# A change to a kernel

A Trainium2 kernel in raw Bass. Each change is traced through the code before it is run; then its result is given, and at the end why.

## The inputs

From the reference program:

~~~python
kernel_name = 'mk_gnn_resnorm_d2_gnn_r8_2a0757'
~~~

The reference program's inputs, by name, type and shape:

~~~text
x: float32 [12500, 128]
src: int32 [200000]
dst: int32 [200000]
edge_attr_128: float32 [200000, 128]
L0_gnn_W_l: float32 [128, 128]
L0_gnn_W_r: float32 [128, 128]
L0_gnn_att: float32 [4, 32]
L0_gnn_bias: float32 [128]
L0_gnn_ln_gamma: float32 [128]
L0_gnn_ln_beta: float32 [128]
L1_gnn_W1: float32 [128, 128]
L1_gnn_b1: float32 [128]
L1_gnn_W2: float32 [128, 128]
L1_gnn_b2: float32 [128]
~~~

## The kernel

This version passes the check below. Parts that the changes do not touch are left out, as marked.

~~~python
from contextlib import ExitStack
import concourse.bass as bass
from concourse import mybir
F32 = mybir.dt.float32
I32 = mybir.dt.int32
ALU = mybir.AluOpType
ACT = mybir.ActivationFunctionType
AX = mybir.AxisListType
P = 128
D = 128
H = 4
C = D // H
T = 8
G = P * T
U = 4
UP = 10
R = 5
HC = C + 1
WC = H * HC + H
NA = 48
DW = D + H
PITCH = 144
# ... lines 23 to 26 left out
LAST = 2
# ... lines 28 to 32 left out
class Group:
# ... lines 34 to 37 left out
    def times(self, a, b=0):
        return a * self.c + b if self.j is None else self.j * (self.u * a) + (a * self.c + b)
    def use(self, a, b, ring=U):
        at = a * (self.c // ring) + b
        return at if self.j is None else self.j * (a * (self.u // ring)) + at
    def at_least(self, n):
        return self.j is not None or self.c >= n
# ... lines 45 to 54 left out
def sweep(eng, groups, step, ends=None, layer=0, back=1):
    def part(tag, j, first, steps, lo, n):
        regs = []
        if ends is not None:
            regs = [eng.alloc_register(f"ends{layer}_{tag}_{k}") for k in range(2 * n)]
            eng.load(regs, ends[0:1, bass.ds(2 * first if j is None else j * (2 * U), 2 * n)])
# ... lines 61 to 67 left out
def walk(eng, tag, groups, step, back, extra=0, wants=()):
    loops = (groups - back) // U
    pool = []
    def part(j, steps, last):
        held, used = [], 0
        for table, width, lag, limit in wants:
            lo, hi = max(steps[0] - lag, 0), min(last - lag, limit)
            n = max(hi - lo, 0) * width
            while len(pool) < used + n:
                pool.append(eng.alloc_register(f"{tag}_{len(pool)}"))
            regs, used = pool[used:used + n], used + n
            if n:
                eng.load(regs, table[0:1, bass.ds(lo * width if j is None else j * (U * width) + lo * width, n)])
# ... lines 81 to 98 left out
class Chain:
# ... lines 100 to 103 left out
    def mark(self, ins):
        self.n += 1
        ins.then_inc(self.sem, 1)
    def link(self, ins):
        self.mark(ins)
        self.eng.wait_ge(self.sem, self.base + self.n)
def build(nc, a, out, edges, groups, blocks):
# ... lines 111 to 116 left out
    with ctx:
# ... lines 118 to 126 left out
        rows = [sb(f"rows{s}", [P, T, PITCH]) for s in range(U)]
        ident = sb("ident", [P, P])
# ... lines 129 to 133 left out
        w1, w2 = sb("w1", [P, D]), sb("w2", [P, D])
# ... lines 135 to 138 left out
        bias, gamma, beta, b2 = (sb(n, [P, D]) for n in ("bias", "gamma", "beta", "b2"))
# ... lines 140 to 177 left out
        ph = [pb(f"ph{s}", [P, T, D]) for s in range(2)]
# ... lines 179 to 192 left out
        lr_bank = [t[:, :, :].rearrange("p t d -> p (t d)").rearrange("p (b k) -> p b k", b=2) for t in ph]
# ... lines 194 to 197 left out
        def S(name):
            if name not in sems:
                sems[name] = nc.alloc_semaphore(name)
            return sems[name]
# ... lines 202 to 218 left out
        row_slots = slots(rows[0]) + slots(rows[1]) + slots(rows[2]) + slots(rows[3])
# ... lines 220 to 232 left out
        with nc.Block() as block:
            @block.sync
            def _(sp):
                for t, n in ((w_lr[:, 0:D], "W_l"), (w_lr[:, DW:DW + D], "W_r")):
                    sp.dma_start(t, a[n]).then_inc(S("products_in"), 16)
                def load(q):
                    if q.at_least(2 * R):
                        sp.wait_ge(S("x_taken"), q.times(1, 1 - 2 * R))
                    s = q.c % (2 * R)
                    sp.dma_start(ring_x[s], x_pair[q.times(1)]).then_inc(S(f"x_in{s}"), 16)
# ... lines 243 to 248 left out
                node_loop(sp, pairs, [(load, 0), (store, 7)])
# ... lines 250 to 256 left out
            def _(pool):
                pool.memset(ident[:, :], 0.0).then_inc(S("ident0"), 1)
                pool.wait_ge(S("ident0"), 1)
                pool.affine_select(out=ident[:, :], in_=ident[:, :], compare_op=ALU.not_equal, fill=1.0,
# ... lines 261 to 270 left out
            def _(pe):
                pe.wait_ge(S("ident_ready"), 1)
                def across(q):
                    pe.wait_ge(S(f"x_in{q.c % (2 * R)}"), q.use(16, 16, 2 * R))
                    if q.at_least(2):
                        pe.wait_ge(S("xT_ready"), q.times(1, -1))
                    for b in range(2):
                        ins = pe.transpose((pT1, pT2)[q.c % 2][:, b * P:(b + 1) * P], ring_x[q.c % (2 * R)][:, b, :],
                                           ident[:, :])
                    ins.then_inc(S("x_taken"), 1)
                def product(q):
                    pe.wait_ge(S("xT_ready"), q.times(1, 1))
                    if not q.at_least(1):
                        pe.wait_ge(S("products_in"), 32)
                        pe.wait_ge(S("linear_ready"), 1)
                    if q.at_least(2):
                        pe.wait_ge(S("xr_ready"), q.times(1, -1))
                        pe.wait_ge(S("self_added"), q.times(1, -1))
                    for b in range(2):
                        ins = pe.matmul(lr_bank[q.c % 2][:, b, 0:DW + D], ring_a[q.c % R][:, b, :], w_lr[:, :],
                                        start=True, stop=True)
                    ins.then_inc(S("lr_ready"), 1)
# ... lines 293 to 296 left out
            def _(act):
# ... lines 298 to 304 left out
                with nc.allow_non_contiguous_dma(reason="one number of each group"):
# ... lines 306 to 319 left out
                def copy_out(q):
                    s = q.c % R
                    act.wait_ge(S("lr_ready"), q.times(1, 1))
                    if q.at_least(R):
# ... lines 324 to 329 left out
                for t, n in ((bias, "bias"), (gamma, "gamma"), (beta, "beta"), (b2, "b2")):
                    act.dma_start(t[:, :], a[n].partition_broadcast(P)).then_inc(S("late_in"), 16)
                for t, n in ((w1, "W1"), (w2, "W2")):
# ... lines 333 to 338 left out
            def _(v):
                done = 0
                def link(ins):
                    nonlocal done
                    done += 1
                    ins.then_inc(S("node_chain"), 1)
# ... lines 345 to 429 left out
        flat_h = [t[:, :, :].rearrange("p t d -> p (t d)") for t in ph]
# ... lines 431 to 440 left out
        def merge_phase(g):
            return 0 if not g.at_least(1) else (g.c - 1) % U + 1
# ... lines 443 to 447 left out
        def left_over(eng, tag, body, left, size, span=None):
            n, n16 = eng.alloc_register(f"{tag}_n"), eng.alloc_register(f"{tag}_n16")
            if span is None:
                span = [eng.alloc_register(f"{tag}_start"), eng.alloc_register(f"{tag}_count")]
                eng.load(span, left)
            eng.reg_mov(n16, 16)
            def one_window():
                body(span[0], lambda: eng.snap(n, min_val=1, max_val=1 << 20), lambda: eng.snap(n16, min_val=1, max_val=1 << 20))
                eng.reg_add(span[0], span[0], size)
                eng.reg_add(n16, n16, 16)
            further_windows(eng, n, span, one_window)
        def add_up(pe, bank, parts):
            for k, part in enumerate(parts):
                ins = pe.matmul(bank, ident[:, :], part, start=(k == 0), stop=(k == len(parts) - 1))
            return ins
        def combine(pe, k):
            return add_up(pe, in_two(sum_bank[k]), [in_two(piece(k, at_x)), two(bias), in_two(piece(k, at_agg)),
# ... lines 465 to 472 left out
        def scaled(act, k, of, bank):
            st = piece(k, at_stat, 24).rearrange("p (b s) -> p b s", b=2)
            for b in range(2):
                ins = act.activation(in_two(of)[:, b, :], in_two(bank)[:, b, :], ACT.Identity,
                                     bias=st[:, b, 10:11], scale=st[:, b, 9:10])
            return ins
        def guess(act, k0, k1, tag, n):
            st = stats_at(k0, k1)
            act.wait_ge(S(f"{tag}_var_eps"), n)
            act.activation(st[:, :, :, 11], st[:, :, :, 8], ACT.Ln).then_inc(S(f"{tag}_log"), 1)
            act.wait_ge(S(f"{tag}_log"), n)
            act.activation(st[:, :, :, 9], st[:, :, :, 11], ACT.Exp, scale=-0.5).then_inc(S(f"{tag}_guess"), 1)
# ... lines 485 to 511 left out
        def stats_of(v, k, bank):
            st = piece(k, at_stat, 24).rearrange("p (b s) -> p b s", b=2)
            for b in range(2):
                ins = v.bn_stats(st[:, b, 0:6], in_two(bank)[:, b, :])
            return ins
        def variances(v, k0, k1, tag, n):
            wait_alone(v, v_waits, S(f"{tag}_stats"), n)
            for k in range(k0, k1):
                st = piece(k, at_stat, 24).rearrange("p (b s) -> p b s", b=2)
                for b in range(2):
                    ins = v.bn_aggr(st[:, b, 6:8], st[:, b, 0:6])
            ins.then_inc(S(f"{tag}_var"), 1)
            st = stats_at(k0, k1)
            v.wait_ge(S(f"{tag}_var"), n)
            v.tensor_scalar(st[:, :, :, 8], st[:, :, :, 7], EPS, None, ALU.add).then_inc(S(f"{tag}_var_eps"), 1)
        def statistics(v, k, bank, tag, n):
            stats_of(v, k, bank).then_inc(S(f"{tag}_stats"), 1)
            variances(v, k, k + 1, tag, n)
        def refine(v, k0, k1, tag, n):
            st = stats_at(k0, k1)
            guess, square = st[:, :, :, 9], st[:, :, :, 11]
# ... lines 533 to 535 left out
            v.scalar_tensor_tensor(square, square, -0.5, st[:, :, :, 8], ALU.mult, ALU.mult).then_inc(S(f"{tag}_error"), 1)
# ... lines 537 to 539 left out
            return v.scalar_tensor_tensor(st[:, :, :, 10], st[:, :, :, 6], -1.0, guess, ALU.mult, ALU.mult)
# ... lines 541 to 554 left out
        with nc.Block() as block:
            @block.sync
            def _(sp):
                base, n, n_more, home = (sp.alloc_register(r) for r in ("sp_base", "sp_n", "sp_n_more", "sp_home"))
# ... lines 559 to 562 left out
                def step(g, near):
                    if g.j is None and g.c >= groups:
                        return
                    if merge_phase(g) == 3:
                        m = merge_of(g)
                        sp.load([home], homes[0:1, bass.ds(m.times(1), 1)])
# ... lines 569 to 585 left out
                last_homes = [sp.alloc_register(f"sp_home{k}") for k in range(LAST)]
                sp.load(last_homes, homes[0:1, spots - LAST:spots])
# ... lines 588 to 594 left out
            def _(pool):
                with pool.Fori(0, groups // U) as j:
                    for s in range(U):
                        wait_alone(pool, pool_waits, S(f"src_in0{s}"), j * 16 + 16)
                        wait_alone(pool, pool_waits, S(f"rows_free0{s}"), j + 1)
                        for t in range(T):
                            pool.indirect_dma_start(rows[s][:, t, 0:DW], None, xl_table[:, :],
# ... lines 602 to 604 left out
            def _(pe):
                n, n_hide, n_in, n_sum, n_win = (pe.alloc_register(r) for r in
# ... lines 607 to 609 left out
                count = lambda r: pe.snap(r, min_val=1, max_val=1 << 20)
# ... lines 611 to 614 left out
                def sources(g):
                    s, h = g.c % U, ph[0]
                    wait_alone(pe, pe_waits, S(f"gathered0{s}"), g.use(16 * T, 16 * T))
                    if g.at_least(1):
                        pe.wait_ge(S("relu_ready"), g.times(2, 0))
                    for t in range(T):
                        pe.matmul(h[:, t, :], rows[s][:, t, 0:D], ident[:, :], start=(t % 4 == 0), stop=False,
                                  is_transpose=True)
                def targets(g, span):
                    s, h = g.c % U, ph[0]
                    def product(xr_of, one_hot, stop):
                        by_tile = one_hot.rearrange("n (t p) -> n t p", t=T)
                        return [pe.matmul(h[:, k:k + 4, :], xr_of[:, :], by_tile[:, k:k + 4, :], start=False, stop=stop)
                                for k in range(0, T, 4)]
                    def further():
                        pe.reg_add(n_hide, n_hide, 1)
                        pe.reg_add(n_in, n_in, 16)
                        wait_alone(pe, pe_waits, S("node_more_made"), count(n_hide))
                        pe.wait_ge(S("xr_more_in"), count(n_in))
                        product(xr_more, node_more, False)[-1].then_inc(S("xr_more_used"), 1)
                        wait_alone(pe, pe_waits, S("xr_more_used"), count(n_hide) + 1)
# ... lines 636 to 639 left out
                    for ins in product(xr_win[s], node_of[g.c % 2][:, :], True):
                        ins.then_inc(S("h_ready"), 1)
                def attend(g):
                    if g.at_least(1):
                        pe.wait_ge(S("logits_made"), g.times(1, 0))
                    out_t = logit_all.rearrange("p (h t) -> p t h", t=T)
                    for t in range(T):
                        if t % 4 == 0:
                            pe.wait_ge(S("relu_ready"), g.times(2, 1 + t // 4))
                        ins = pe.matmul(out_t[:, t, :], relu_h[0][:, t, :], att_heads[:, :], start=(t == 0), stop=(t == T - 1))
                    ins.then_inc(S("products_ready"), 1)
                def turn_pens(g):
                    pe.wait_ge(S("pens_made"), g.times(1, 1))
                    pe.transpose(pens_across[:, 0:P], pen_first[g.c % 2][:, T - 1:T].to_broadcast([P, H]), ident[:, :])
                    return pe.transpose(pens_across[:, P:2 * P], pen_last[g.c % 2][:, 0:1].to_broadcast([P, H]), ident[:, :])
                def sum_up(g, span):
                    w = wmsg[g.c % 2]
                    def visit(k):
                        pe.reg_add(n_win, n_win, 1)
                        for t in range(T):
                            ins = pe.matmul(pA[k][:, 0:WC], edge_of[k][:, t, :], w[:, t, :],
                                            start=(t == 0), stop=(t == T - 1))
                        return ins
                    def further():
                        pe.reg_add(n_sum, n_sum, 1)
                        wait_alone(pe, pe_waits, S("edge_more_made"), count(n_sum))
                        visit(1).then_inc(S("edge_more_used"), 1)
                        wait_alone(pe, pe_waits, S("edge_more_used"), count(n_sum) + 1)
                        pe.sem_inc(S("summed"), 1)
                        wait_alone(pe, pe_waits, S("win_ready"), count(n_win))
                    further_windows(pe, n, span, further)
                    pe.wait_ge(S("edge_of_made"), g.times(1, 1))
                    ins = visit(0)
                    if not (g.j is None and g.c + 2 >= groups):
                        ins = turn_pens(g + 2)
                    ins.then_inc(S("summed"), 1)
                def pick_last(g):
                    wait_alone(pe, pe_waits, S("win_ready"), count(n_win))
# ... lines 678 to 685 left out
                for _ in range(24):
                    pe.matmul(pA[0][:, 0:P], ident[:, :], ident[:, :], start=True, stop=True)
                pe.matmul(pA[1][:, 256:512], ident[:, :], w_lr[:, 0:256], start=True, stop=True)
                def step(g, near):
                    more = not (g.j is None and g.c >= groups)
                    beyond = not (g.j is None and g.c + 1 >= groups)
                    if not g.at_least(1):
# ... lines 693 to 698 left out
                    if more:
                        pe.wait_ge(S("run_ready"), g.times(1, 1))
                        run_h = by_head(run)
                        pe.transpose(pT1[0:H, 0:P], run_h[:, :, T - 1], ident[:, :])
                        pe.transpose(pT1[0:H, P:2 * P], run_h[:, :, 0], ident[:, :]).then_inc(S("ends_across"), 1)
                    if beyond:
                        targets(g + 1, near(g + 1))
                    if more:
                        wait_alone(pe, pe_waits, S("carry_ready"), g.times(1, 1))
                        pe.transpose(back[:, 0:H], carry_f[:, 0:P], ident[0:H, 0:H])
                        pe.transpose(back[:, H:2 * H], carry_b[:, 1:P + 1], ident[0:H, 0:H])\
# ... lines 710 to 712 left out
                    if g.at_least(1):
# ... lines 714 to 716 left out
                    if not g.at_least(1):
                        turn_pens(g + 1).then_inc(S("first_turned"), 1)
                    if g.at_least(1):
# ... lines 720 to 724 left out
            def _(act):
                n, n_win, n_out, node = (act.alloc_register(r) for r in ("act_n", "act_n_win", "act_n_out", "act_node"))
                act.reg_mov(n_win, 0)
                act.reg_mov(n_out, 0)
                count = lambda r: act.snap(r, min_val=1, max_val=1 << 20)
                home = act.alloc_register("act_home")
                act.sem_inc(S("x1_out"), 16)
                act.load([home], homes[0:1, 0:1])
                act.dma_start(e_table.rearrange("(q p b) h -> p q (b h)", p=P, b=2),
                              e_self[:, :, :].rearrange("p (q b) h -> p q (b h)", b=2)).then_inc(S("e_out"), 16)
                def merge_load(m):
                    wait_alone(act, act_waits, S("win_out"), count(n_out) + 16)
                    load_sums(act, home, 0, "m_sums_in")
                def next_home(m):
                    act.load([home], homes[0:1, bass.ds(m.times(1, 1), 1)])
# ... lines 740 to 754 left out
                def relu(g):
                    for half, k in enumerate(range(0, T, 4)):
                        h = ph[0][:, k:k + 4, :]
                        act.wait_ge(S("h_ready"), g.times(2, half + 1))
                        act.activation(relu_h[0][:, k:k + 4, :], h, ACT.Relu, scale=1.0 - GAT_SLOPE)\
# ... lines 760 to 763 left out
                def keep(g, span, between):
                    def visit(k):
                        act.reg_add(n_win, n_win, 1)
                        act.reg_add(n_out, n_out, 16)
                        act.wait_ge(S("summed"), count(n_win))
                        act.wait_ge(S("win_out"), count(n_out))
                        act.activation(win[:, :], pA[k][:, 0:WC], ACT.Copy).then_inc(S("win_ready"), 1)
                        if k == 0 and not (g.j is None and g.c + 2 >= groups):
                            take_pens()
                        if merge_phase(g + 1) == 1:
                            wait_alone(act, act_waits, S("m_sums_in"), merge_of(g + 1).times(16, 16))
                        act.wait_ge(S("win_ready"), count(n_win))
                        at = act.snap(node, min_val=0, max_val=nodes - 1)
                        act.dma_start(bass.AP(sums_table.tensor, at * WC, [[WC, P], [1, WC]]), win[:, :])\
                           .then_inc(S("win_out"), 16)
                    def further():
                        visit(1)
# ... lines 781 to 784 left out
                    visit(0)
# ... lines 786 to 791 left out
                def enlarge(g):
                    act.wait_ge(S(f"near_in0{g.c % U}"), g.use(16, 16))
                    act.activation(dst_big[g.c % 2][:, :], dst_near[g.c % U][:, :], ACT.Copy, scale=BIG).then_inc(S("big_made"), 1)
                def distance(g):
# ... lines 796 to 798 left out
                    if g.at_least(2):
                        act.wait_ge(S("h_ready"), g.times(2, -2))
                    ids = dst_row[s][:, 1:1 + G].rearrange("n (p t) -> n p t", t=T)
                    act.activation(in_tiles(node_of[g.c % 2][:, :]), ids, ACT.Abs, scale=-1.0, bias=first_node[:, s:s + 1])\
                       .then_inc(S("distance_made"), 1)
                def node_one_hot(g):
                    of = node_of[g.c % 2][:, :]
                    act.wait_ge(S("distance_made"), g.times(1, 1))
                    act.activation(of, of, ACT.Relu, scale=-1.0, bias=one[:, :]).then_inc(S("node_of_made"), 1)
                def step(g, near):
                    later = not (g.j is None and g.c + 2 >= groups)
                    if not g.at_least(1):
# ... lines 811 to 834 left out
                    if g.at_least(1):
# ... lines 836 to 847 left out
                last_homes = act_last[:] = [act.alloc_register(f"act_home{k}") for k in range(LAST)]
                act.load(last_homes, homes[0:1, spots - LAST:spots])
                act.reg_add(n_out, n_out, 16)
                wait_alone(act, act_waits, S("win_out"), count(n_out))
# ... lines 852 to 854 left out
            def _(v):
                n, n_hide, n_hide_link, n_sum, n_sum_link = (v.alloc_register(r) for r in (
# ... lines 857 to 859 left out
                count = lambda r: v.snap(r, min_val=1, max_val=1 << 20)
# ... lines 861 to 872 left out
                def further_one_hots(g, span):
                    s = g.c % U
                    first, ids = first_node[:, s:s + 1], dst_row[s][:, 1:1 + G].rearrange("n (p t) -> n p t", t=T)
                    def further():
                        v.reg_add(n_hide, n_hide, 1)
                        wait_alone(v, v_waits, S("node_of_made"), g.times(1, 1))
                        wait_alone(v, v_waits, S("node_more_used"), count(n_hide))
                        v.tensor_scalar(first, first, float(P), None, ALU.add).then_inc(S("more_chain"), 1)
                        v.wait_ge(S("more_chain"), count(n_hide))
                        v.tensor_scalar(in_tiles(node_more), ids, first, None, ALU.is_equal).then_inc(S("node_more_made"), 1)
                        wait_alone(v, v_waits, S("node_more_made"), count(n_hide))
# ... lines 884 to 896 left out
                def maxima(g):
                    soft.at(g.times(SOFT_LINKS))
                    v.wait_ge(S("products_ready"), g.times(1, 1))
                    linear = rows[g.c % U][:, :, D:DW].rearrange("p t h -> p h t")
# ... lines 901 to 906 left out
                def weigh(g):
# ... lines 908 to 910 left out
                    v.tensor_tensor(heads[:, :, :, 0:C], rows[s][:, :, 0:D].rearrange("p t (h c) -> p t h c", h=H),
                                    weights.rearrange("p h t -> p t h").unsqueeze(3).to_broadcast([P, T, H, C]), ALU.mult)\
                     .then_inc(S(f"rows_free0{s}"), 1)
                def carry(g):
                    if g.at_least(1):
# ... lines 916 to 930 left out
                def edge_one_hot(g, span):
# ... lines 932 to 935 left out
                    one_hot = lambda k: v.tensor_tensor(edge_of[k][:, :, :], dst_rel[:, :].unsqueeze(2).to_broadcast([P, T, P]),
                                                        near_row.unsqueeze(1).to_broadcast([P, T, P]), ALU.is_equal)
                    def further():
                        v.reg_add(n_sum, n_sum, 1)
                        wait_alone(v, v_waits, S("edge_more_used"), count(n_sum))
                        one_hot(1).then_inc(S("edge_more_made"), 1)
                        wait_alone(v, v_waits, S("edge_more_made"), count(n_sum))
                        v.tensor_scalar(dst_rel[:, :], dst_rel[:, :], -float(P), None, ALU.add)\
                         .then_inc(S("rel_chain"), 1)
                        wait_alone(v, v_waits, S("rel_chain"), count(n_sum))
                    further_windows(v, n, span, further)
                    one_hot(0).then_inc(S("edge_of_made"), 1)
# ... lines 948 to 989 left out
                def step(g, near):
                    last = g + -1
                    more = not (g.j is None and g.c >= groups)
                    if not g.at_least(1):
# ... lines 994 to 1001 left out
                    if g.at_least(1):
# ... lines 1003 to 1007 left out
                    if g.at_least(1):
# ... lines 1009 to 1033 left out
                for f in range(LAST):
                    v.tensor_tensor(in_two(piece(1 + f, at_norm)), in_two(piece(1 + f, at_x)), two(bias), ALU.add)
# ... lines 1036 to 1046 left out
        with nc.Block() as block:
            @block.tensor
            def _(pe):
# ... lines 1050 to 1054 left out
                left_over(pe, "pe0l", rest_products, homes[:, spots:spots + 2], SPAN)
            @block.scalar
            def _(act):
                span = [act.alloc_register(f"act0l_{n}") for n in ("start", "count")]
                act.load(span, homes[:, spots:spots + 2])
# ... lines 1060 to 1068 left out
                n64 = act.alloc_register("act_n64")
# ... lines 1070 to 1087 left out
                left_over(act, "act0l", rest_scales, homes[:, spots:spots + 2], SPAN, span)
            @block.vector
            def _(v):
                last = Chain(v, S("last_chain"))
                def inverse_root(tag, after):
                    for k, b in last_pieces():
                        ins = v.bn_stats(stat_of(k, b)[:, 0:6], row_of(k, after, b))
                    ins.then_inc(S(f"{tag}_stats"), 1)
                    variances(v, 1, 1 + LAST, tag, 1)
                    st = stats_at(1, 1 + LAST)
                    v.wait_ge(S(f"{tag}_guess"), 1)
                    last.link(v.tensor_tensor(st[:, :, :, 11], st[:, :, :, 9], st[:, :, :, 9], ALU.mult))
                    last.link(v.scalar_tensor_tensor(st[:, :, :, 11], st[:, :, :, 11], -0.5, st[:, :, :, 8], ALU.mult, ALU.mult))
                    last.link(v.scalar_tensor_tensor(st[:, :, :, 9], st[:, :, :, 11], 1.5, st[:, :, :, 9], ALU.add, ALU.mult))
# ... lines 1102 to 1111 left out
                for k, b in last_pieces():
                    ins = v.scalar_tensor_tensor(row_of(k, at_self, b), row_of(k, at_agg, b), stat_of(k, b)[:, 6:7],
                                                 gamma[:, :], ALU.subtract, ALU.mult)
                last.link(ins)
                for k, b in last_pieces():
                    ins = v.scalar_tensor_tensor(row_of(k, at_agg, b), row_of(k, at_self, b), stat_of(k, b)[:, 9:10],
                                                 row_of(k, at_out, b), ALU.mult, ALU.add)
                last.link(ins)
                inverse_root("last_b", at_agg)
                for k, b in last_pieces():
                    ins = v.tensor_scalar(row_of(k, at_out, b), row_of(k, at_agg, b), stat_of(k, b)[:, 6:7],
                                          stat_of(k, b)[:, 9:10], ALU.subtract, ALU.mult)
                    if b == 1:
                        ins.then_inc(S("last_made"), 1)
                def rest_steps(start, n, n16):
                    links = [0]
                    def link(ins):
                        links[0] += 1
                        ins.then_inc(S(f"rest_link{links[0]}"), 1)
# ... lines 1131 to 1133 left out
                    v.sem_inc(S("rest_exp_in"), 1)
                    wait_alone(v, v_waits, S("rest_exp"), n())
                    weights_out(v, 0, 1, link)
                    weighted(v, 0).then_inc(S("rest_agg"), 1)
                    wait_alone(v, v_waits, S("rest_added"), n())
                    statistics(v, 0, sum_bank[0], "rest_a", n())
                    refine(v, 0, 1, "rest_a", n()).then_inc(S("rest_a_offset"), 1)
                    wait_alone(v, v_waits, S("rest_a_normed"), n())
                    by_gamma(v, 0).then_inc(S("rest_gamma"), 1)
                    wait_alone(v, v_waits, S("rest_residual"), n())
                    statistics(v, 0, out_of_bank[0], "rest_b", n())
                    refine(v, 0, 1, "rest_b", n()).then_inc(S("rest_b_offset"), 1)
                left_over(v, "v0l", rest_steps, homes[:, spots:spots + 2], SPAN)
        stat = [sb(f"stat{s}", [P, 2, 12]) for s in range(R)]
        rooms = room
        dst_all = rooms[:, groups * T:2 * groups * T].bitcast(I32).rearrange("p (g t) -> p g t", t=T)
        rel_all = rooms[:, 2 * groups * T:3 * groups * T].rearrange("p (g t) -> p g t", t=T)
        by_tile = [t[:, :].rearrange("p (t n) -> p t n", t=T) for t in node_of]
        edge_buf = [edge_of[0][:, :, :], edge_of[1][:, :, :], by_tile[0], by_tile[1]]
        edge_more, rel_more = prod[:, :, :], dst_rel[:, :]
# ... lines 1154 to 1160 stand in the diff
        windows = groups + EXTRA
        left = starts[:, windows:windows + 2]
        def in_range(g, n):
            return g.j is not None or 0 <= g.c < n
        with nc.Block() as block:
            @block.sync
            def _(sp):
                sp.dma_start(dst_all, bass.AP(a["dst"].tensor, 1, [[T, P], [G, groups], [1, T]])).then_inc(S("dsts_in"), 16)
                def rows_of(start):
                    at = sp.snap(start, min_val=0, max_val=nodes - P)
                    return bass.AP(x1_table.tensor, at * D, [[D, P], [1, D]])
                def load(g, parts=P):
                    s = g.c % U
                    sp.wait_ge(S("neigh_summed"), g.times(1, 1))
                    if g.at_least(BACK):
                        sp.dma_start(src_idx[s][:, :], bass.AP(a["src"].tensor, g.times(G), [[T, P], [1, T]]))\
                          .then_inc(S(f"src_in1{s}"), 16)
                    src = bass.AP(a["edge_attr"].tensor, g.times(G * D), [[T * D, parts], [1, T * D]])
                    sp.dma_start(attr[s][0:parts].rearrange("p t d -> p (t d)"), src).then_inc(S(f"attr_in{s}"), 16)
                def load_window(k, start):
                    wait_alone(sp, sp_waits, S("x1_used"), k.times(1, 1))
                    sp.dma_start(x1_slot[k.c % U], rows_of(start)).then_inc(S(f"x1_in{k.c % U}"), 16)
                def step(g, near):
                    if in_range(g, groups):
                        load(g, P if g.j is not None else min(P, -(-(edges - g.c * G) // T)))
                    if in_range(g + -2, windows):
                        load_window(g + -2, near(0, g + -2)[0])
                walk(sp, "sp1", groups, step, BACK, EXTRA, [(starts, 1, 2, windows)])
                def load_left(start, n, n16):
                    wait_alone(sp, sp_waits, S("left_done"), n())
                    sp.dma_start(x1_slot[0], rows_of(start)).then_inc(S("left_in"), 16)
                left_over(sp, "sp1l", load_left, left, P)
            @block.gpsimd
            def _(pool):
                with pool.Fori(0, groups // U) as j:
                    for s in range(U):
                        wait_alone(pool, pool_waits, S(f"src_in1{s}"), j * 16 + 16)
                        for t in range(T):
                            pool.indirect_dma_start(rows[s][:, t, 0:D], None, x1_table[:, :],
                                                    bass.IndirectOffsetOnAxis(ap=src_idx[s][:, t:t + 1], axis=0))\
                                .then_inc(S(f"gathered1{s}"), 16)
            @block.tensor
            def _(pe):
# ... lines 1204 to 1214 stand in the diff
                def sum_group(g, span):
                    s = g.c % U
# ... lines 1217 to 1233 stand in the diff
                    pe.wait_ge(S("hT_made"), k.times(1, 1))
                    pe.transpose(across_bank, x1_slot[s], ident[:, :]).then_inc(S("x1_across"), 1)
                def up(k):
                    pe.wait_ge(S("hT_made"), k.times(1, 2))
                    pe.wait_ge(S("act_made"), k.times(1, 1))
# ... lines 1239 to 1246 stand in the diff
                            stage(g + -lag)
                    if in_range(g, groups):
                        sum_group(g, near(0, g))
                walk(pe, "pe1", groups, step, BACK, EXTRA, [(spans, 2, 0, groups)])
                def products_left(start, n, n16):
                    wait_alone(pe, pe_waits, S("left_in"), n16())
                    pe.transpose(across_bank, x1_slot[0], ident[:, :]).then_inc(S("left_across"), 1)
# ... lines 1254 to 1265 stand in the diff
                def bias_to(of, ready):
                    act.activation(of, z_bank, ACT.Identity, bias=b1[:, 0:1])
# ... lines 1268 to 1275 stand in the diff
                    bias_to(h_slot[k.c % 2], "z_biased")
                def finish(k, start):
                    st = stat[k.c % 2][:, 0, :]
                    act.wait_ge(S("f_var"), k.times(1, 1))
# ... lines 1280 to 1286 stand in the diff
                def step(g, near):
                    if in_range(g, windows):
                        add_b1(g)
                    if in_range(g + -1, windows):
                        finish(g + -1, near(0, g + -1)[0])
                walk(act, "act1", groups, step, 1, EXTRA, [(starts, 1, 1, windows)])
                wait_alone(act, act_waits, S("rows_out"), 16 * windows + 32)
                act.sem_inc(S("left_done"), 1)
                def finish_left(start, n, n16):
                    st = stat[0][:, 0, :]
                    wait_alone(act, act_waits, S("left_z"), n())
                    bias_to(h_slot[0], "left_zb")
# ... lines 1299 to 1310 stand in the diff
                v.reg_mov(n_sum, 0)
                count = lambda: v.snap(n_sum, min_val=1, max_val=1 << 20)
                v.sem_inc(S("added"), U)
                v.sem_inc(S("hT_made"), 1)
                v.sem_inc(S("act_made"), 1)
                v.tensor_copy(row_bank, node_row[:, :])
                v.wait_ge(S("dsts_in"), 16)
                v.tensor_tensor(rel_all, dst_all, firsts[:, :].unsqueeze(2).to_broadcast([P, groups, T]), ALU.subtract)\
                 .then_inc(S("rel_made"), 1)
                v.wait_ge(S("rel_made"), 1)
                def nodes_from(first):
                    return neigh_t[:, bass.ds(v.snap(first, min_val=0, max_val=nodes - 1), P)]
                def one_hot(of, rel):
                    return v.tensor_tensor(of, rel.unsqueeze(2).to_broadcast([P, T, P]),
                                           row_bank.unsqueeze(1).to_broadcast([P, T, P]), ALU.is_equal)
                def rel_of(g):
                    return rel_all[:, bass.ds(g.times(1), 1), :].rearrange("p g t -> p (g t)")
                def mark(g):
                    v.wait_ge(S("neigh_summed"), g.times(1, 1))
                    one_hot(edge_buf[g.c % U], rel_of(g)).then_inc(S("edge_made"), 1)
                def mark_further(g, span):
                    def further():
# ... lines 1333 to 1335 left out
                        v.wait_ge(S("rel_more"), count())
                        one_hot(edge_more, rel_more).then_inc(S("again_made"), 1)
                        v.wait_ge(S("again_summed"), count())
                        v.tensor_tensor(nodes_from(at), nodes_from(at), more_bank, ALU.add).then_inc(S("more_added"), 1)
                        v.wait_ge(S("more_added"), count())
                    v.tensor_copy(rel_more, rel_of(g)).then_inc(S("rel_copied"), 1)
                    wait_alone(v, v_waits, S("rel_copied"), g.times(1, 1))
                    v.reg_mov(at, span[0])
                    further_windows(v, n, span, further)
                def add(g, span):
                    v.wait_ge(S("neigh_summed"), g.times(1, U + 1))
                    v.tensor_tensor(nodes_from(span[0]), nodes_from(span[0]), banks[g.c % U], ALU.add)\
                     .then_inc(S("added"), 1)
                    v.wait_ge(S("added"), g.times(1, U + 1))
                def hidden(of, start, ready):
                    v.scalar_tensor_tensor(of, across_bank, 2.0, nodes_from(start), ALU.mult, ALU.add).then_inc(S(ready), 1)
                def leaky_of(of, ready):
                    v.scalar_tensor_tensor(of, of, MLP_SLOPE, z_bank, ALU.mult, ALU.max).then_inc(S(ready), 1)
                def h_in(k, start):
                    wait_alone(v, v_waits, S("x1_across"), k.times(1, 1))
                    wait_alone(v, v_waits, S("z_made"), k.times(1, 1))
                    hidden(hT_slot[k.c % 2], start, "hT_made")
                def leaky(k):
                    v.wait_ge(S("z_biased"), k.times(1, 1))
                    leaky_of(h_slot[k.c % 2], "act_made")
# ... lines 1361 to 1367 stand in the diff
                    st = stat[k.c % 2][:, 0, :]
                    v.wait_ge(S("f_std"), k.times(1, 1))
                    v.reciprocal(st[:, 9:10], st[:, 8:9]).then_inc(S("f_recip"), 1)
                    v.wait_ge(S("f_recip"), k.times(1, 1))
                    v.scalar_tensor_tensor(st[:, 10:11], st[:, 6:7], -1.0, st[:, 9:10], ALU.mult, ALU.mult)\
                     .then_inc(S("f_offset"), 1)
                def step(g, near):
                    if in_range(g, groups):
                        mark(g)
                    if in_range(g + -2, windows):
                        leaky(g + -2)
                    if in_range(g + -3, windows):
                        stats(g + -3)
                        invert(g + -3)
                    if in_range(g + -LAG, groups):
                        add(g + -LAG, near(1, g + -LAG))
                    if in_range(g + -1, windows):
                        h_in(g + -1, near(2, g + -1)[0])
                    if in_range(g, groups):
                        mark_further(g, near(0, g))
                walk(v, "v1", groups, step, BACK, EXTRA, [(spans, 2, 0, groups), (spans, 2, LAG, groups), (starts, 1, 1, windows)])
                def steps_left(start, n, n16):
                    st = stat[0][:, 0, :]
                    wait_alone(v, v_waits, S("left_across"), n())
                    hidden(hT_slot[0], start, "left_hT")
# ... lines 1393 to 1399 stand in the diff
                    v.reciprocal(st[:, 9:10], st[:, 8:9]).then_inc(S("left_recip"), 1)
                    wait_alone(v, v_waits, S("left_recip"), n())
                    v.scalar_tensor_tensor(st[:, 10:11], st[:, 6:7], -1.0, st[:, 9:10], ALU.mult, ALU.mult)\
                     .then_inc(S("left_offset"), 1)
                left_over(v, "v1l", steps_left, left, P)
def kernel(**inputs):
    import numpy as np
    import concourse.bacc as bacc
    from concourse.bass_utils import run_bass_kernel_spmd
    x = np.ascontiguousarray(inputs["x"])
    src, dst = np.asarray(inputs["src"]), np.asarray(inputs["dst"])
    n, edges = x.shape[0], src.shape[0]
    blocks = -(-(n + 1) // (2 * UP * P)) * 2 * UP
    groups = -(-edges // (U * G)) * U
    spare = groups * G - edges
    arrays = {
        "x": np.concatenate([x, np.zeros((blocks * P - n, D), x.dtype)]),
        "src": np.concatenate([src, np.zeros(spare, src.dtype)]),
        "dst": np.concatenate([np.full(1, -1, dst.dtype), dst, np.full(spare, blocks * P - 1, dst.dtype),
                               np.full(1, blocks * P, dst.dtype)]),
        "edge_attr": np.ascontiguousarray(inputs["edge_attr_128"]),
        "att": np.ascontiguousarray(inputs["L0_gnn_att"]).reshape(D),
    }
    for name, of in (("W_l", "L0_gnn_W_l"), ("W_r", "L0_gnn_W_r"), ("bias", "L0_gnn_bias"), ("gamma", "L0_gnn_ln_gamma"),
                     ("beta", "L0_gnn_ln_beta"), ("W1", "L1_gnn_W1"), ("b1", "L1_gnn_b1"), ("W2", "L1_gnn_W2"),
                     ("b2", "L1_gnn_b2")):
        arrays[name] = np.ascontiguousarray(inputs[of])
# ... lines 1427 to 1433 left out
~~~

## The check

Each version is built for the chip and then run in the instruction-level simulator with its race detector on. The run must end, and the outputs must be finite and agree with the reference within bounds. A version can fail by a data race, a semaphore race, a deadlock, NaN or inf, wrong values, a read of memory that it has not written, or a refusal by the build. The simulator fills memory that was never written with NaN and refuses most reads of bytes that still belong to an earlier tile.

## Change 1, to the kernel above

~~~diff
--- before.py
+++ after.py
@@ -1154,7 +1154,8 @@
         attr = [dst_row[s][:, 0:G].bitcast(F32).rearrange("p (t d) -> p t d", t=T) for s in range(U)]
         banks = [t[:, 0:P] for t in (pA[0], pA[1], pT1, pT2)]
         more_bank, row_bank = ph[0][:, 0, :], ph[1][:, 0, :]
-        across_bank, z_bank, out_bank = ph[0][:, 1, :], ph[0][:, T // 2, :], ph[1][:, T // 2, :]
+        across_bank, z_bank = ph[0][:, 1, :], ph[0][:, T // 2, :]
+        out_banks = [ph[1][:, T // 2 + k, :] for k in range(2)]
         x1_slot = [relu_h[1][:, t, :] for t in range(U)]
         hT_slot, h_slot = [relu_h[1][:, t, :] for t in (4, 5)], [relu_h[1][:, t, :] for t in (6, 7)]
         out_slot = [relu_h[0][:, t, :] for t in range(2)]
@@ -1204,11 +1205,12 @@
                 n, n_sum = pe.alloc_register("pe1_n"), pe.alloc_register("pe1_n_sum")
                 pe.reg_mov(n_sum, 0)
                 pe.sem_inc(S("neigh_summed"), U)
-                def visit(bank, s, one_hot):
-                    for k, m in enumerate((attr[s], rows[s][:, :, 0:D])):
-                        for t in range(T):
-                            ins = pe.matmul(bank, m[:, t, :], one_hot[:, t, :], start=(k == 0 and t == 0),
-                                            stop=(k == 1 and t == T - 1))
+                def add_attr(bank, s, one_hot):
+                    for t in range(T):
+                        pe.matmul(bank, attr[s][:, t, :], one_hot[:, t, :], start=(t == 0), stop=False)
+                def add_rows(bank, s, one_hot):
+                    for t in range(T):
+                        ins = pe.matmul(bank, rows[s][:, t, 0:D], one_hot[:, t, :], start=False, stop=(t == T - 1))
                     return ins
                 pe.sem_inc(S("x1_used"), U)
                 pe.sem_inc(S("z_made"), 2)
@@ -1217,17 +1219,19 @@
                     def further():
                         pe.reg_add(n_sum, n_sum, 1)
                         pe.wait_ge(S("again_made"), pe.snap(n_sum, min_val=1, max_val=1 << 20))
-                        visit(more_bank, s, edge_more).then_inc(S("again_summed"), 1)
+                        add_attr(more_bank, s, edge_more)
+                        add_rows(more_bank, s, edge_more).then_inc(S("again_summed"), 1)
                     wait_alone(pe, pe_waits, S(f"attr_in{s}"), g.use(16, 16))
+                    pe.wait_ge(S("added"), g.times(1, 1))
+                    pe.wait_ge(S("edge_made"), g.times(1, 1))
+                    add_attr(banks[s], s, edge_buf[s])
                     wait_alone(pe, pe_waits, S(f"gathered1{s}"), g.use(16 * T, 16 * T))
                     further_windows(pe, n, span, further)
-                    pe.wait_ge(S("added"), g.times(1, 1))
-                    pe.wait_ge(S("edge_made"), g.times(1, 1))
-                    visit(banks[s], s, edge_buf[s]).then_inc(S("neigh_summed"), 1)
-                def product_down(h, x1):
-                    pe.matmul(out_bank, ident[:, :], x1, start=True, stop=False)
-                    pe.matmul(out_bank, ident[:, :], b2[:, :], start=False, stop=False)
-                    return pe.matmul(out_bank, h, w2[:, :], start=False, stop=True)
+                    add_rows(banks[s], s, edge_buf[s]).then_inc(S("neigh_summed"), 1)
+                def product_down(bank, h, x1):
+                    pe.matmul(bank, ident[:, :], x1, start=True, stop=False)
+                    pe.matmul(bank, ident[:, :], b2[:, :], start=False, stop=False)
+                    return pe.matmul(bank, h, w2[:, :], start=False, stop=True)
                 def across(k):
                     s = k.c % U
                     pe.wait_ge(S(f"x1_in{s}"), k.use(16, 16))
@@ -1239,8 +1243,9 @@
                     pe.matmul(z_bank, w1[:, :], hT_slot[k.c % 2], start=True, stop=True).then_inc(S("z_made"), 1)
                 def down(k):
                     pe.wait_ge(S("act_made"), k.times(1, 2))
-                    pe.wait_ge(S("normed"), k.times(1, 1))
-                    product_down(h_slot[k.c % 2], x1_slot[k.c % U]).then_inc(S("x1_used"), 1)
+                    if k.at_least(1):
+                        pe.wait_ge(S("normed"), k.times(1, 0))
+                    product_down(out_banks[k.c % 2], h_slot[k.c % 2], x1_slot[k.c % U]).then_inc(S("x1_used"), 1)
                 def step(g, near):
                     for stage, lag in ((across, 0), (up, 1), (down, 2)):
                         if in_range(g + -lag, windows):
@@ -1254,12 +1259,14 @@
                     wait_alone(pe, pe_waits, S("left_hT"), n())
                     pe.matmul(z_bank, w1[:, :], hT_slot[0], start=True, stop=True).then_inc(S("left_z"), 1)
                     wait_alone(pe, pe_waits, S("left_act"), n())
-                    product_down(h_slot[0], x1_slot[0]).then_inc(S("left_sum"), 1)
+                    product_down(out_banks[0], h_slot[0], x1_slot[0]).then_inc(S("left_sum"), 1)
                 left_over(pe, "pe1l", products_left, left, P)
             @block.scalar
             def _(act):
                 act.sem_inc(S("normed"), 1)
                 act.sem_inc(S("rows_out"), 32)
+                left_span = [act.alloc_register(f"act1l_{of}") for of in ("start", "count")]
+                act.load(left_span, left)
                 def out_rows(start):
                     at = act.snap(start, min_val=0, max_val=nodes - P)
                     return bass.AP(out.tensor, at * D, [[D, P], [1, D]])
@@ -1268,8 +1275,8 @@
                     act.activation(z_bank, z_bank, ACT.Identity, bias=b1[:, 0:1]).then_inc(S(ready), 1)
                 def root(st, ready):
                     act.activation(st[:, 8:9], st[:, 7:8], ACT.Sqrt, bias=eps[:, 0:1]).then_inc(S(ready), 1)
-                def scale(of, st, ready):
-                    act.activation(of, out_bank, ACT.Identity, bias=st[:, 10:11], scale=st[:, 9:10]).then_inc(S(ready), 1)
+                def scale(of, bank, st, ready):
+                    act.activation(of, bank, ACT.Identity, bias=st[:, 10:11], scale=st[:, 9:10]).then_inc(S(ready), 1)
                 def add_b1(k):
                     act.wait_ge(S("z_made"), k.times(1, 3))
                     act.wait_ge(S("x1_used"), k.times(1, 3))
@@ -1280,7 +1287,7 @@
                     root(st, "f_std")
                     act.wait_ge(S("rows_out"), k.times(16, 16))
                     act.wait_ge(S("f_offset"), k.times(1, 1))
-                    scale(out_slot[k.c % 2], st, "normed")
+                    scale(out_slot[k.c % 2], out_banks[k.c % 2], st, "normed")
                     wait_alone(act, act_waits, S("normed"), k.times(1, 2))
                     wait_alone(act, act_waits, S("rows_out"), k.times(16, 32))
                     act.dma_start(out_rows(start), out_slot[k.c % 2]).then_inc(S("rows_out"), 16)
@@ -1299,12 +1306,12 @@
                     wait_alone(act, act_waits, S("left_var"), n())
                     root(st, "left_std")
                     wait_alone(act, act_waits, S("left_offset"), n())
-                    scale(out_slot[0], st, "left_normed")
+                    scale(out_slot[0], out_banks[0], st, "left_normed")
                     wait_alone(act, act_waits, S("left_normed"), n())
                     act.dma_start(out_rows(start), out_slot[0]).then_inc(S("left_out"), 16)
                     wait_alone(act, act_waits, S("left_out"), n16())
                     act.sem_inc(S("left_done"), 1)
-                left_over(act, "act1l", finish_left, left, P)
+                left_over(act, "act1l", finish_left, left, P, left_span)
             @block.vector
             def _(v):
                 n, at, n_sum = (v.alloc_register(r) for r in ("v1_n", "v1_at", "v1_n_sum"))
@@ -1361,7 +1368,7 @@
                 def stats(k):
                     st = stat[k.c % 2][:, 0, :]
                     v.wait_ge(S("x1_used"), k.times(1, 5))
-                    v.bn_stats(st[:, 0:6], out_bank).then_inc(S("f_stats"), 1)
+                    v.bn_stats(st[:, 0:6], out_banks[k.c % 2]).then_inc(S("f_stats"), 1)
                     wait_alone(v, v_waits, S("f_stats"), k.times(1, 1))
                     v.bn_aggr(st[:, 6:8], st[:, 0:6]).then_inc(S("f_var"), 1)
                 def invert(k):
@@ -1393,7 +1400,7 @@
                     wait_alone(v, v_waits, S("left_zb"), n())
                     leaky_of(h_slot[0], "left_act")
                     wait_alone(v, v_waits, S("left_sum"), n())
-                    v.bn_stats(st[:, 0:6], out_bank).then_inc(S("left_stats"), 1)
+                    v.bn_stats(st[:, 0:6], out_banks[0]).then_inc(S("left_stats"), 1)
                     wait_alone(v, v_waits, S("left_stats"), n())
                     v.bn_aggr(st[:, 6:8], st[:, 0:6]).then_inc(S("left_var"), 1)
                     wait_alone(v, v_waits, S("left_std"), n())
~~~

### Trace

1. The hunks, in order.
- `out_bank` (`ph[1][:, 4, :]`) becomes `out_banks`, which are `ph[1][:, 4, :]` and `ph[1][:, 5, :]`, each [128, 128] fp32 in PSUM.
- `visit` splits into `add_attr` (8 matmuls, `start` on t = 0) and `add_rows` (8 matmuls, no `start`, `stop` on t = 7).
- `sum_group`: the waits on `added` and `edge_made` and `add_attr(banks[s], ...)` move ahead of the `gathered1{s}` wait and `further_windows`; `product_down` takes a bank.
- `down`: the wait on `normed` goes from k + 1 to k and is skipped for k = 0; the output goes to `out_banks[k.c % 2]`.
- `products_left` uses `out_banks[0]`.
- ScalarE loads `left_span` at the block's start.
- `scale` takes a bank: `finish` passes `out_banks[k.c % 2]`, `finish_left` passes `out_banks[0]` and `left_over` gets `left_span`.
- `stats` reads `out_banks[k.c % 2]`; `steps_left` reads `out_banks[0]`.

2. Where do the two slots lie? `ph[s]` is `[P, T, D]`, 8 × 128 × 4 = 4096 bytes per partition, two banks. `lr_bank` splits it with `b=2` into halves of 512 values, and `sources` sets `start=(t % 4 == 0)`; both treat t = 0..3 and t = 4..7 as one bank each. Slot 4 covers bytes 2048 to 2559 and slot 5 covers bytes 2560 to 3071. Both are in the second bank of `ph[1]`, on all 128 partitions. The allocation `pb` is left out, but `product` writes 260 columns from the start of each half and `targets` writes 512 per matmul, which needs the halves of these tensors to be banks. So `out_banks` names two column ranges of one bank.

3. The semaphore counts. `normed` starts at 1 (`act.sem_inc(S("normed"), 1)`), and `scale` of window j brings it to j + 2. `x1_used` starts at U = 4, and `down(j)` brings it to j + 5.
- Before: `down(k)` waits `normed >= k + 1`, so `scale(k-1)` is complete.
- After: `down(k)` waits `normed >= k`, so only `scale(k-2)` is complete.
- k = 0: no wait. k = 1: `normed >= 1`, met by the seed. k = 2: `normed >= 2`, `scale(0)` done. k = 7: `normed >= 7`, `scale(5)` done.
For bytes this is enough. `down(k)` overwrites slot k % 2, last read by `scale(k-2)` and `stats(k-2)`, and `scale(k-2)` follows `stats(k-2)` through `f_var` and `f_offset`. U = 4 is even, so `k.c % 2` keeps its parity over loop trips.

4. Does another wait put `down(k)` after `scale(k-1)`, the ScalarE read of the other slot? Take k = 1. `down(1)` waits `act_made >= 3`; the seed is 1, so this is `leaky(1)`. `leaky(1)` waits `z_biased >= 2`, which is `add_b1(1)`. ScalarE's `step(g)` runs `add_b1(g)` first and then `finish(g-1)`, so `add_b1(1)` stands before `finish(0)`. On VectorE, `step(3)` runs `leaky(1)`, then `stats(0)` and `invert(0)`. `scale(0)` waits `f_offset >= 1`, which `invert(0)` raises, so it comes after `leaky(1)` as well. The earlier TensorE waits in `step(3)` are `across(3)` on `x1_in3 >= 16` (`load_window(3)`) and on `hT_made >= 4` (`h_in(2)`), and `up(2)` on `hT_made >= 4` and `act_made >= 3`. `h_in(2)` is in VectorE's `step(3)`, after `stats(0)` and `invert(0)`. That gives a chain from VectorE's `stats(0)` to `down(1)`, but it passes through no ScalarE instruction of `finish(0)` later than `root`.

5. The VectorE reader. `stats(0)` raises `f_stats`, VectorE waits on it, and `h_in(2)` is issued later and raises `hT_made` to 4. `across(3)` waits for that value before `down(1)` is issued. So `bn_stats` on slot 4 is complete before TensorE writes slot 5; this pair is ordered.

6. The ScalarE reader. `invert(0)` raises `f_offset` to 1, which releases `scale(0)` to read slot 4 (once `rows_out >= 16`, met by the seed of 32). VectorE goes on to `add` and `h_in(2)`, which releases `across(3)`, `up(2)` and `down(1)`. Neither branch waits for the other: `down(1)` needs `normed >= 1` only, and `scale(0)` needs nothing from `down(1)`. TensorE's three writes to slot 5 and ScalarE's read of slot 4 are unordered, in one bank and in all four quadrants. The Trainium skill, page "PSUM — Partial Sum Buffer", states that two engines on the same bank and quadrant collide even at disjoint columns, and that the guard must go by bank, not by address. The same pair recurs as `down(k)` against `scale(k-1)` for every k from 1 to `windows - 1`. The removed wait was the line that ordered it.

7. Written-bits in that bank. `product_down` opens with `start=True`, which clears the bits of the whole bank but no data. The group of window k − 1 is finished by then, since the same page states that matmuls start and complete in program order. The values in the other slot stay readable, so no sum is altered.

8. The split group in `banks[s]`. Between `add_attr` and `add_rows`, `further` runs a group with `start` in `more_bank`, the first bank of `ph[0]`. `banks` are `pA[0]`, `pA[1]`, `pT1`, `pT2`, separate tensors whose allocation is left out. The order of accumulation is still attr, then rows. `add_attr` reads `attr[s]` after `attr_in{s}` and `edge_buf[s]` after `edge_made >= g + 1`, and it writes `banks[s]` after `added >= g + 1` (seed 4, so `add(g-4)`). `rows[s]` is read only after `gathered1{s}`. `neigh_summed` still sits on the last matmul.

9. Can the earlier waits form a cycle with `further`? `mark(g)` raises `edge_made` at the head of VectorE's `step(g)`, before `mark_further(g)`, and needs only `neigh_summed >= g + 1` (group g − 4). `add(g-4)` runs in `step(g - 4 + LAG)`, ahead of `mark_further` in that step. It precedes `mark_further(g)` for LAG ≤ 4; the value of `LAG` is left out. No printed line yields a cycle.

10. `left_span`. The names `act1l_start` and `act1l_count` were allocated by `left_over` before; with `span` given, that branch is skipped, so no name is doubled. Two registers live longer. `starts` is read in the same block by `walk`, so its writer lies in an earlier block or in lines left out. In the left-over pass, ScalarE waits `rows_out >= 16 * windows + 32` before `left_done`, and `left_in` follows from it, so `out_banks[0]` is free of readers.

11. Weighing. Steps 3, 5, 7 to 10 show no fault in bytes, sums or progress. Step 6 leaves a TensorE write and a ScalarE read of one PSUM bank without any ordering, on every window after the first. It is a missing edge, independent of timing. The outputs would be right if only byte overlap counted, so a pass is the remaining possibility, should conflicts be tracked by address alone. The forecast is a data race in the form of a PSUM bank conflict between `down(k)` and `scale(k-1)`.

Verdict before the run: it fails with a data race (chance of passing: 17 in 100).

### Result

The version failed with a data race.

~~~text
PsumBankConflict: PSUM bank conflict (core 0): PE WRITE(ph1) and the earlier Activation READ(ph1) both use PSUM bank 3, partitions 0-31, and nothing orders them: the earlier instruction is Activation instruction #2879 and engine PE is only synchronized with Activation instructions through #2878.
Prior Instruction I-5999 : ACT Activation wait:S[f_offset]>=R[Activation_tmp_5989] out=[dt.float32@relu_h0_set:[[1024, 128], [1, 128]]] in=[dt.float32@ph1_set+512:[[1024, 128], [1, 128]], dt.float32@stat0_set+10:[[24, 128], [1, 1]], dt.float32@stat0_set+9:[[24, 128], [1, 1]], 0] func=ActivationFunctionType.Identity  update:S[normed]++1
Current Instruction I-5592 :  PE Matmult wait:S[normed]>=R[PE_tmp_5589] out=[dt.float32@ph1_set+640:[[1024, 128], [1, 128]]] in=[dt.float32@relu_h1_set+128:[[1024, 128], [1, 128]], dt.float32@ident_set:[[128, 128], [1, 128]]] start_tensor_calc=True stop_tensor_calc=False tile_size=(128, 128) tile_position=(0, 0) 
~~~

## Trying a fix

Step 6 found it: PE's write to `ph1_set+640` is `down(k)` on slot 5, ACT's read of `ph1_set+512` is `scale(k-1)` on slot 4, both bank 3. The odd output needs its own bank: `ph[1]`'s first, once constant `row_bank` sits in unused `relu_h[0][:, 2, :]`.

~~~diff
--- before.py
+++ after.py
@@ -1154,7 +1154,7 @@
         attr = [dst_row[s][:, 0:G].bitcast(F32).rearrange("p (t d) -> p t d", t=T) for s in range(U)]
         banks = [t[:, 0:P] for t in (pA[0], pA[1], pT1, pT2)]
-        more_bank, row_bank = ph[0][:, 0, :], ph[1][:, 0, :]
+        more_bank, row_bank = ph[0][:, 0, :], relu_h[0][:, 2, :]
         across_bank, z_bank = ph[0][:, 1, :], ph[0][:, T // 2, :]
-        out_banks = [ph[1][:, T // 2 + k, :] for k in range(2)]
+        out_banks = [ph[1][:, k, :] for k in (T // 2, 0)]
         x1_slot = [relu_h[1][:, t, :] for t in range(U)]
         hT_slot, h_slot = [relu_h[1][:, t, :] for t in (4, 5)], [relu_h[1][:, t, :] for t in (6, 7)]
~~~

Consecutive windows now write different banks, and `normed >= k` orders `down(k)` after `scale(k-2)` on its own bank. Moving `row_bank` takes VectorE's unordered `one_hot` reads out of the odd bank. `out_slot` uses only slots 0 and 1 of `relu_h[0]`, and `rel_made` still follows the copy. The remaining risk is a left-out use of slot 2 or a second fault in the split sums or `left_span`; neither shows in the printed lines. Chance of passing: 88 in 100.

The patched version passed the check.

With the outputs in the two banks of `ph[1]`, the simulator reports no conflict; the patched version was not run on a chip. It cures the fault and keeps the relaxed `normed` wait. It gives up the PSUM place of `row_bank`, so `one_hot` in `mark` reads both inputs from SBUF. "unused" holds for the printed lines; lines 1333 to 1335 and the allocations of `relu_h`, `room` and `neigh_t` are left out, so another use or an alias of slot 2 is ruled out by the pass alone. No run tested a hunk alone.

## Why change 1 failed

The deciding rule comes from the Trainium skill, page "PSUM — Partial Sum Buffer": two engines on one bank and quadrant collide even at disjoint columns, so the guard goes by bank. In the original kernel, `pe.wait_ge(S("normed"), k.times(1, 1))` ordered `down(k)` after `scale(k-1)`, and a single `out_bank` sufficed.

On a chip (not run), an overlap in time would, by that page, raise `PSUM_COLLISION` and could give `scale` wrong data.

The trace in hindsight. The forecast was right, and step 6 decided it, built on the bank arithmetic of step 2 and the `normed` counts of step 3.

Step 2 inferred bank alignment although `pb` is left out; the message confirms one bank for offsets 512 and 640. The doubt of step 11, tracking "by address alone", is settled: the check goes by bank and partitions.

Step 8 rested on the unprinted allocation of `banks`, step 9 on the unprinted `LAG`, step 10 on the unprinted writer of `starts`. The patched version keeps the `add_attr`/`add_rows` split and `left_span`, and its pass closes those doubts for the simulator only.

Step 5 recounted `down(1)` alone, and its ordering does not carry over to the last window. For k = `windows - 1`, `across(k+2)` and `up(k+1)` are out of range, and `leaky(k)` precedes `stats(k-1)` on VectorE. By the printed lines the failing version therefore also left `down(k)` unordered against the `bn_stats` read of the other slot in the same bank. The message does not report this pair. The patched version needs no order there, since the two slots lie in different banks.

To carry over. When a PSUM buffer is doubled so that a wait can be relaxed by one step, compute the offsets of both slots against the 2 KiB bank. If they share a bank and quadrant, accesses by two different engines to the two slots must still be ordered one way or the other, reads included.
